# A change to a kernel

A Trainium2 kernel in raw Bass. Each change is traced through the code before it is run; then its result is given, and at the end why.

## The inputs

From the reference program:

~~~python
kernel_name = 'mk_decoder_postln_d1_seqx_r4_51a430'
~~~

The reference program's inputs, by name, type and shape:

~~~text
x: float32 [4, 1024, 256]
ctx_1024: float32 [4, 154, 256]
L0_attn_W_in: float32 [1024, 256]
L0_attn_conv_w: float32 [512, 1, 4]
L0_attn_conv_b: float32 [512]
L0_attn_W_x: float32 [33, 512]
L0_attn_A_log: float32 [512, 16]
L0_attn_D_param: float32 [512]
L0_attn_W_dt: float32 [512, 1]
L0_attn_b_dt: float32 [512]
L0_attn_W_out: float32 [256, 512]
L0_xattn_Wq: float32 [256, 16, 16]
L0_xattn_Wk: float32 [256, 16, 16]
L0_xattn_Wv: float32 [256, 16, 16]
L0_xattn_bq: float32 [16, 16]
L0_xattn_bk: float32 [16, 16]
L0_xattn_bv: float32 [16, 16]
L0_xattn_Wo: float32 [16, 16, 256]
L0_xattn_bo: float32 [256]
L0_ffn_gate_W: float32 [256, 4]
L0_ffn_gate_b: float32 [4]
L0_ffn_W1: float32 [4, 256, 256]
L0_ffn_b1: float32 [4, 256]
L0_ffn_g1: float32 [4, 256]
L0_ffn_be1: float32 [4, 256]
L0_ffn_W2: float32 [4, 256, 256]
L0_ffn_b2: float32 [4, 256]
L0_ffn_g2: float32 [4, 256]
L0_ffn_be2: float32 [4, 256]
~~~

## The kernel

This version passes the check below. Parts that the changes do not touch are left out, as marked.

~~~python
import concourse.bass as bass
from concourse import mybir
from contextlib import ExitStack
import numpy as np
F32 = mybir.dt.float32
BF16 = mybir.dt.bfloat16
ALU = mybir.AluOpType
ACT = mybir.ActivationFunctionType
AX = mybir.AxisListType
P = 128
BATCH, L, DM = 4, 1024, 256
DI, NS, TAPS = 512, 16, 4
CT = DI // P
KT = DM // P
HALF = 512
TT = L // P
TC = 256
HALO = TAPS - 1
CPB = L // TC
NCH = BATCH * CPB
CTT = TC // P
PARTS = 3
BC = 2 * NS
# ... lines 24 to 30 stand in the diff
HG = P // BLK
G = NH // HG
SM = P
# ... lines 34 to 40 stand in the diff
        def sem(name):
# ... lines 42 to 48 stand in the diff
        negA = sb("negA", [P, CT * NS])
        diag_D = sb("diag_D", [P, CT, P])
        sel_bc_sb = sb("sel_bc_sb", [PARTS * BC, NS, P], BF16)
# ... lines 52 to 61 stand in the diff
        c_bc = sb("c_bc", [P, 2, NS, TC])
        decay = sb("decay", [P, RING, CT, TC])
        state = sb("state", [P, RING, CT, TC])
        state_c = sb("state_c", [P, RING, CT, TC])
# ... lines 66 to 73 stand in the diff
        var = sb("var", [P, CTT])
        lnv = sb("lnv", [P, CTT])
        rstd = sb("rstd", [P, CTT])
# ... lines 77 to 92 stand in the diff
        s_cb = [[sem(f"s_cb{q}{h}") for h in range(2)] for q in range(2)]
        s_x1 = [sem(f"s_x1{q}") for q in range(2)]
        s_cst = sem("s_cst")
# ... lines 96 to 109 stand in the diff
        s_dt = sem("s_dt")
        s_u = sem("s_u")
# ... lines 112 to 115 left out
        s_carry = sem("s_carry")
# ... lines 117 to 122 stand in the diff
        s_mv = sem("s_mv")
# ... lines 124 to 126 left out
        def at(i, per, more=0):
            b, r = i
            return r * per + more if b is None else b * (CPB * per) + (r * per + more)
        def shift(i, n):
            return (i[0], i[1] + n)
        def is_first(i):
            return i[0] is None and i[1] == 0
# ... lines 134 to 137 left out
        def tokens(i, more=0, count=TC):
# ... lines 139 to 149 left out
        def _(sp):
# ... lines 151 to 158 left out
            def load_c(k):
# ... lines 160 to 164 left out
                sp.wait_ge(s_y, count)
                for h in range(2):
                    n = NS // 2
                    sp.dma_start(c_bc[:, q, h * n:(h + 1) * n, :],
                                 c_dram[bass.ds(at(k, NS, h * n), n), :].partition_broadcast(P)).then_inc(s_cb[q][h], 16)
# ... lines 170 to 176 stand in the diff
                if settle:
                    store_x1(shift(i, -2))
                    sp.wait_ge(s_x1[i[1] % 2], loads(shift(i, -2)))
                    load_res(i)
            def store_x1(k):
# ... lines 182 to 190 stand in the diff
            sp.dma_start(ident_sb[:, :], ident).then_inc(s_const, 16)
            sp.dma_start(w_out_sb[:, :, :], w_out.rearrange("(k p) n -> p k n", p=P)).then_inc(s_const, 16)
# ... lines 193 to 196 left out
            for dst, src in ahead:
                sp.dma_start(dst, src).then_inc(s_ahead, 16)
            turns(sp, turn)
            store_x1((None, NCH - 2))
            store_x1((None, NCH - 1))
            sp.wait_ge(s_x1[0], 16 * NCH // 2)
# ... lines 203 to 235 stand in the diff
                last.then_inc(s_proj, 1)
            def step_row(k):
# ... lines 238 to 252 stand in the diff
                nc.tensor.matmul(w_ps[:, 0:DM], ident_sb[:, :], res[:, k[1] % 2, t, :], start=False, stop=True)\
# ... lines 254 to 260 stand in the diff
            def add_state(i, n):
# ... lines 262 to 285 stand in the diff
                    elif prepare:
# ... lines 287 to 289 left out
                    elif finish:
                        add_state(last, NS + n - LAG)
                    for place, what in work:
# ... lines 293 to 343 stand in the diff
                nc.scalar.activation(dt_sb[:, k[1] % 2, j, :], w_ps[:, 0:TC], ACT.Abs,
                                     scale=col("W_dt", j), bias=col("b_dt", j)).then_inc(s_abs, 1)
                nc.scalar.activation(relu[:, j, :], w_ps[:, 0:TC], ACT.Relu,
                                     scale=col("W_dt", j), bias=col("b_dt", j)).then_inc(s_abs, 1)
            def softplus(k):
# ... lines 349 to 357 stand in the diff
            def normalise(k):
                act.wait_ge(s_nw, at(k, 7, 7))
                for t in range(CTT):
                    tile = res[:, k[1] % 2, t, :]
                    nc.scalar.activation(tile, tile, ACT.Identity, scale=rstd[:, t:t + 1],
                                         bias=shift_sb[:, t:t + 1]).then_inc(s_norm, 1)
            def guess(k):
                act.wait_ge(s_nw, at(k, 7, 1))
                nc.scalar.activation(lnv[:, :], var[:, :], ACT.Ln).then_inc(s_ln, 1)
                act.wait_ge(s_ln, at(k, 2, 1))
                nc.scalar.activation(rstd[:, :], lnv[:, :], ACT.Exp, scale=-0.5).then_inc(s_ln, 1)
            def step(i, n):
                for j in range(CT):
                    if j == 0:
                        if n == 0:
                            act.wait_ge(s_dt, at(i, 1, 1))
                        act.wait_ge(s_scan, at(i, NS * CT, n * CT + CT))
                        if n >= RING or not is_first(i):
                            nc.scalar.activation(carry[:, (n - RING) % NS, :], state[:, n % RING, :, TC - 1],
                                                 ACT.Copy).then_inc(s_carry, 1)
# ... lines 378 to 395 stand in the diff
                        if place == n:
# ... lines 397 to 422 stand in the diff
                q = k[1] % 2
                pool.wait_ge(s_sp, at(k, 2, 2))
                nc.gpsimd.tensor_tensor(dt_sb[:, q, :, :], dt_sb[:, q, :, :], relu[:, :, :], ALU.add).then_inc(s_dt, 1)
            def make_u(k):
# ... lines 427 to 436 stand in the diff
                nc.gpsimd.tensor_tensor(mean[:, :], stats[:, :, 1], stats[:, :, 4], ALU.add).then_inc(s_mv, 1)
                nc.gpsimd.tensor_tensor(newt[:, :], stats[:, :, 1], stats[:, :, 4], ALU.subtract).then_inc(s_mv, 1)
                nc.gpsimd.tensor_tensor(var[:, :], stats[:, :, 2], stats[:, :, 5], ALU.add).then_inc(s_mv, 1)
# ... lines 440 to 448 left out
            def newton(k):
# ... lines 450 to 456 left out
                nc.gpsimd.tensor_tensor(newt[:, :], one_half, newt[:, :], ALU.subtract).then_inc(s_nw, 1)
                pool.wait_ge(s_nw, at(k, 7, 5))
                nc.gpsimd.tensor_tensor(rstd[:, :], rstd[:, :], newt[:, :], ALU.mult).then_inc(s_nw, 1)
# ... lines 460 to 473 stand in the diff
                    pool.wait_ge(s_scan, at(i, NS * CT, (RING + n + 1) * CT))
                    pool.wait_ge(s_sum, at(i, NS, n + 1))
                    nc.gpsimd.tensor_tensor(state_c[:, n % RING, :, :], state[:, n % RING, :, :],
# ... lines 477 to 481 left out
            for c, value in enumerate((0.5, 1.5, 1.0 / DM, LN_EPS, -0.5)):
                nc.gpsimd.memset(coef[:, c, :], value).then_inc(s_coef, 1)
            half, one_half, per_dm, eps, minus_half = (coef[:, c, :] for c in range(5))
# ... lines 485 to 536 stand in the diff
                nc.vector.bn_stats(stats[:, t, :], res[:, q, t, :]).then_inc(s_st, 1)
# ... lines 538 to 561 left out
            def step(i, n, prepare, between):
# ... lines 563 to 568 left out
                elif prepare:
                    make_bu(shift(i, 1), 0, 0)
                between(4 * n + 2)
# ... lines 572 to 589 stand in the diff
                            what()
                for n in range(NS):
# ... lines 592 to 627 stand in the diff
        def sb(name, shape, dt=F32):
            return ctx.enter_context(nc.sbuf_tensor(name, shape, dt))
        def sem(name):
# ... lines 631 to 637 stand in the diff
        xa = sb("xa", [P, TT, DM])
        xt = sb("xt", [P, TT, DM])
        x1T = sb("x1T_sb", [P, KT, L])
        xT = sb("xT2_sb", [P, KT, L])
# ... lines 642 to 674 left out
        s_const = sem("a_const")
        s_prep = sem("a_prep")
        s_split = sem("a_split")
# ... lines 678 to 703 left out
        s_r = sem("a_r")
# ... lines 705 to 709 left out
        s_gate = sem("a_gate")
# ... lines 711 to 731 left out
# ... lines 732 to 738 stand in the diff
# ... lines 739 to 741 left out
        def _(sp):
            def load_x1(b, dst, ready):
                sp.dma_start(dst, x1[bass.ds(b * L, L), :].rearrange("(t p) n -> p t n", p=P)).then_inc(ready, 16)
            def load_ctx(b):
                sp.dma_start(ctx_sb[:, :, :], ctxT[:, bass.ds(b * S, S)].rearrange("(k p) n -> p k n", p=P)).then_inc(s_ctx, 16)
            load_ctx(0)
# ... lines 748 to 753 stand in the diff
                if more:
                    sp.wait_ge(s_xt, b * TRB + TRB)
                    load_x1(b + 1, stage, s_stage)
                    sp.wait_ge(s_kv, b * 3 + 3)
# ... lines 758 to 858 left out
                def project(t, groups):
                    for g in groups:
                        last = nc.tensor.matmul(ps[:, t % 4, 0:DM], oT[:, g, t * P:(t + 1) * P], wo_sb[:, g, :],
                                                start=g == 0, stop=g == G - 1)
                    if g == G - 1:
                        last.then_inc(s_proj, 1)
# ... lines 865 to 967 left out
            def guess(b, n):
                cols = TT if n in (0, NORMS - 1) else TG * E
                act.wait_ge(s_nw, b * NWB + 5 * n + 1)
                nc.scalar.activation(lnv[:, 0:cols], var[:, 0:cols], ACT.Ln).then_inc(s_ln, 1)
                act.wait_ge(s_ln, b * LNB + 2 * n + 1)
                nc.scalar.activation(rstd[:, 0:cols], lnv[:, 0:cols], ACT.Exp, scale=-0.5).then_inc(s_ln, 1)
# ... lines 974 to 1074 left out
        def _(dve):
# ... lines 1076 to 1091 left out
            def newton(b, n):
                cols, at = COUNTS[n], b * NWB + 5 * n
                v, r, w = var[:, 0:cols], rstd[:, 0:cols], newt[:, 0:cols]
                dve.wait_ge(s_ln, b * LNB + 2 * n + 2)
                nc.vector.tensor_tensor(w, r, r, ALU.mult).then_inc(s_nw, 1)
                dve.wait_ge(s_nw, at + 2)
                nc.vector.tensor_tensor(w, w, v, ALU.mult).then_inc(s_nw, 1)
                dve.wait_ge(s_nw, at + 3)
                nc.vector.tensor_scalar(w, w, -0.5, 1.5, ALU.mult, ALU.add).then_inc(s_nw, 1)
                dve.wait_ge(s_nw, at + 4)
                nc.vector.tensor_tensor(r, r, w, ALU.mult).then_inc(s_nw, 1)
                dve.wait_ge(s_nw, at + 5)
# ... lines 1104 to 1149 left out
            def normalise(n, scales, done):
                for i in range(TG):
                    for e in range(E):
                        c = i * E + e
                        tile = big[:, n, i, e * DM:(e + 1) * DM]
                        last = nc.vector.tensor_scalar(tile, tile, mean[:, c:c + 1], scales[:, c:c + 1],
                                                       ALU.subtract, ALU.mult)
                    last.then_inc(done, 1)
# ... lines 1158 to 1295 left out
            dve.wait_ge(s_split, 5)
            nc.vector.tensor_copy(brow[2 * BLK:3 * BLK, :], left[2 * BLK:3 * BLK, :]).then_inc(s_split, 1)
            dve.wait_ge(s_split, 6)
            maxima(0)
# ... lines 1300 to 1306 stand in the diff
    channels = lambda a: a.rearrange("(k p) n -> p k n", p=P)
    with ExitStack() as ctx:
        ident_sb = ctx.enter_context(nc.sbuf_tensor("ident_sb", [P, P], F32))
        s_ahead = ctx.enter_context(nc.semaphore("s_ahead"))
        w, ahead = {}, []
        for name, shape, source in (
                ("wq", [P, KT, G * P], channels(wq)), ("bqk", [P, 2 * G], bqk), ("wk", [P, KT, G * P], channels(wk)),
                ("wv", [P, KT, G * P], channels(wv)), ("bv", [P, G * P], bv.partition_broadcast(P)),
                ("swap", [P, P], swap), ("wo", [P, G, DM], channels(wo)), ("w1", [P, KT, E * DM], channels(w1)),
# ... lines 1316 to 1327 stand in the diff
    for q in range(PARTS):
        for n in range(NS):
            sel_bc[BC * q + n, n, :] = one
    sel_p = np.zeros((PROJ, P), np.float32)
    sel_p[PROJ - 1] = 1
    swap = np.zeros((P, P), np.float32)
# ... lines 1334 to 1337 left out
    ones3 = np.zeros((3 * BLK, P), np.uint16)
    ones3[0::BLK] = one
    before = np.tri(E, k=-1, dtype=np.float32).reshape(E * E)
    return dict(ident=np.eye(P, dtype=np.float32), sel_bc=sel_bc, sel_p=sel_p, swap=swap, ones3=ones3, before=before)
def _layout(inputs):
    f32 = np.float32
    attn = lambda n: np.asarray(inputs["L0_attn_" + n])
    xatt = lambda n: np.asarray(inputs["L0_xattn_" + n])
    ffn = lambda n: np.asarray(inputs["L0_ffn_" + n])
    per_channel = lambda a: a.reshape(CT, P, -1).transpose(1, 0, 2).reshape(P, -1)
    def heads(w, spare=0):
# ... lines 1349 to 1352 left out
# ... lines 1353 to 1360 stand in the diff
    wo[0, HD] = xatt("bo")
# ... lines 1362 to 1368 stand in the diff
        bqk=np.concatenate([heads(xatt("bq")).reshape(G, P).T, heads(xatt("bk"), 1).reshape(G, P).T], 1),
        bv=heads(xatt("bv"), HD),
        w1=ffn("W1").transpose(1, 0, 2).reshape(DM, E * DM), w2=ffn("W2").reshape(E * DM, DM),
# ... lines 1372 to 1378 stand in the diff
    from concourse.bass_utils import run_bass_kernel_spmd
# ... lines 1380 to 1382 left out
    for name in _ARGS:
        a = np.ascontiguousarray(data[name])
        arrays["in_" + name] = a
        args.append(nc.dram_tensor("in_" + name, a.shape, mybir.dt.from_np(a.dtype), kind="ExternalInput").ap())
# ... lines 1387 to 1390 left out
~~~

## The check

Each version is built for the chip and then run in the instruction-level simulator with its race detector on. The run must end, and the outputs must be finite and agree with the reference within bounds. A version can fail by a data race, a semaphore race, a deadlock, NaN or inf, wrong values, a read of memory that it has not written, or a refusal by the build. The simulator fills memory that was never written with NaN and refuses most reads of bytes that still belong to an earlier tile.

## Change 1, to the kernel above

~~~diff
--- before.py
+++ after.py
@@ -24,7 +24,8 @@
 PROJ = PARTS * BC + 1
 LN_EPS = 1e-5
 PAR = {"A_log": (0, NS), "conv_w": (64, TAPS), "conv_b": (80, 1), "D": (84, 1), "W_dt": (88, 1), "b_dt": (92, 1)}
-PAR_COLS = 96
+MASKS = 96
+PAR_COLS = 98
 NL = L // HALF
 NH, HD, S = 16, 16, 154
 BLK = 32
@@ -34,7 +35,7 @@
 SR = S - SM
 E = 4
 TG = 4
-def mamba_block(nc, x, xT, w_in, w_x, w_out, par, ident_sb, ident, sel_bc, sel_p, c_dram, x1, ahead, s_ahead):
+def mamba_block(nc, x, xT, w_in, cw, w_x, w_out, par, ident_sb, ident, sel_bc, sel_p, c_dram, x1, ahead, s_ahead):
     with ExitStack() as ctx:
         def sb(name, shape, dt=F32):
             return ctx.enter_context(nc.sbuf_tensor(name, shape, dt))
@@ -42,7 +43,8 @@
             return ctx.enter_context(nc.semaphore(name))
         RING = 4
         LAG = 2
-        w_in_sb = sb("w_in_sb", [P, KT, 2 * DI])
+        w_conv = sb("w_conv", [P, TAPS, KT, DI])
+        w_gate = sb("w_gate", [P, KT, DI])
         w_x_sb = sb("w_x_sb", [P, CT, PROJ])
         w_out_sb = sb("w_out_sb", [P, CT, DM])
         par_sb = sb("par_sb", [P, PAR_COLS])
@@ -52,10 +54,7 @@
         sel_p_sb = sb("sel_p_sb", [PROJ, P])
         xT_sb = sb("xT_sb", [P, 2, KT, HALO + TC])
         xs = sb("xs", [P, 2, CT, TC])
-        x_raw = sb("x_raw", [P, CT, HALO + TC])
-        tnh = sb("tnh", [P, CT, TC])
-        tnh_z = sb("tnh_z", [P, CT, TC])
-        gate = sb("gate", [P, 2, CT, TC])
+        gate = sb("gate", [P, 2, CTT, DI])
         relu = sb("relu", [P, CT, TC])
         dt_sb = sb("dt_sb", [P, 2, CT, TC])
         u_sb = sb("u_sb", [P, 2, CT, TC])
@@ -66,8 +65,11 @@
         carry = sb("carry", [P, NS, CT])
         rest = sb("rest", [PARTS * BC, TC])
         proj = sb("proj", [PROJ, 2, TC])
+        lead = sb("lead", [PARTS * BC, TC], BF16)
         parts = sb("parts", [PARTS * BC, 2, TC], BF16)
-        y_sb = sb("y_sb", [P, CT, TC])
+        yg = sb("yg", [P, CTT, DI])
+        y_sb = sb("y_sb", [P, CTT, DI])
+        zc = y_sb
         res = sb("res", [P, 2, CTT, DM])
         stats = sb("stats", [P, CTT, 6])
         mean = sb("mean", [P, CTT])
@@ -77,16 +79,21 @@
         newt = sb("newt", [P, CTT])
         shift_sb = sb("shift_sb", [P, CTT])
         coef = sb("coef", [P, 5, CTT])
+        w_conv_raw = state_c[:, 0, :, :].rearrange("p a b -> p (a b)").rearrange("p (k n) -> p k n", k=KT)
+        cw_sb = state_c[:, 1:3, :, :].rearrange("p r a b -> p (r a b)").rearrange("p (t n) -> p t n", t=TAPS)
         def bank(name, n=1):
             return ctx.enter_context(nc.psum_tensor(name, [P, n * HALF], F32))
         b_ps = [bank("b_ps0"), bank("b_ps1")]
         bu_ps = [bank(f"bu_ps{k}") for k in range(3)]
-        y_ps = bank("y_ps", 2)
+        y_ps = bank("y_ps", CTT)
         w_ps = bank("w_ps")
         def col(name, j, k=0):
             first, per = PAR[name]
             return par_sb[:, first + j * per + k:first + j * per + k + 1]
         s_in_w = sem("s_in_w")
+        s_gate_w = sem("s_gate_w")
+        s_par_in = sem("s_par_in")
+        s_wc = sem("s_wc")
         s_const = sem("s_const")
         s_xT = [sem(f"s_xT{q}") for q in range(2)]
         s_res = [sem(f"s_res{q}") for q in range(2)]
@@ -96,14 +103,14 @@
         s_par = sem("s_par")
         s_coef = sem("s_coef")
         s_in = sem("s_in")
-        s_conv0 = sem("s_conv0")
-        s_conv = sem("s_conv")
-        s_tanh = sem("s_tanh")
+        s_xc = sem("s_xc")
+        s_zc = sem("s_zc")
         s_silu = sem("s_silu")
         s_gate = sem("s_gate")
         s_proj = sem("s_proj")
         s_projc = sem("s_projc")
         s_split = sem("s_split")
+        s_lead = sem("s_lead")
         s_step = sem("s_step")
         s_abs = sem("s_abs")
         s_sp = sem("s_sp")
@@ -117,6 +124,8 @@
         s_sc = sem("s_sc")
         s_sum = sem("s_sum")
         s_y = sem("s_y")
+        s_yb = sem("s_yb")
+        s_yc = sem("s_yc")
         s_out = sem("s_out")
         s_r = sem("s_r")
         s_st = sem("s_st")
@@ -170,7 +179,7 @@
             def turn(i, prepare, finish, settle):
                 k = shift(i, 1)
                 if i[0] is not None or i[1] + 2 < NCH:
-                    sp.wait_ge(s_in, at(i, 6, 6))
+                    sp.wait_ge(s_in, at(i, 4, 4))
                     load_xT(shift(i, 2))
                 if prepare:
                     load_c(k)
@@ -182,9 +191,12 @@
                 q = k[1] % 2
                 sp.wait_ge(s_norm, at(k, CTT, 2 * CTT))
                 sp.dma_start(x1[tokens(k), :].rearrange("(t p) n -> p t n", p=P), res[:, q, :, :]).then_inc(s_x1[q], 16)
-            sp.dma_start(w_in_sb[:, :, :], w_in.rearrange("(k p) n -> p k n", p=P)).then_inc(s_in_w, 16)
+            w_halves = w_in.rearrange("(k p) (h n) -> p k h n", p=P, h=2)
+            sp.dma_start(w_conv_raw[:, :, :], w_halves[:, :, 0, :]).then_inc(s_in_w, 16)
+            sp.dma_start(cw_sb[:, :, :], cw.partition_broadcast(P)).then_inc(s_in_w, 16)
             load_xT((None, 0))
-            sp.dma_start(par_sb[:, :], par).then_inc(s_in_w, 16)
+            sp.dma_start(par_sb[:, :], par).then_inc(s_par_in, 16)
+            sp.dma_start(w_gate[:, :, :], w_halves[:, :, 1, :]).then_inc(s_gate_w, 16)
             sp.dma_start(w_x_sb[:, :, :], w_x.rearrange("(k p) n -> p k n", p=P)).then_inc(s_const, 16)
             sp.dma_start(sel_p_sb[:, :], sel_p).then_inc(s_const, 16)
             sp.dma_start(sel_bc_sb[:, :, :], sel_bc.bitcast(BF16)).then_inc(s_const, 16)
@@ -203,33 +215,38 @@
             sp.wait_ge(s_x1[1], 16 * NCH // 2)
         @block.tensor
         def _(pe):
-            def x_tile(k, j):
-                q, skip = k[1] % 2, HALO if k[1] % CPB == 0 else 0
+            def conv(k, j):
+                q, first = k[1] % 2, k[1] % CPB == 0
                 if j == 0:
                     pe.wait_ge(s_xT[q], loads(k))
                     if not is_first(k):
                         pe.wait_ge(s_abs, at(k, 2 * CT, 0))
                         pe.wait_ge(s_r, at(k, CTT, 0))
+                elif j == 2:
+                    pe.wait_ge(s_xc, at(k, CT, 2))
+                at_col = (j % 2) * TC
+                for back in range(TAPS):
+                    skip = back if first else 0
+                    for c in range(KT):
+                        last = nc.tensor.matmul(w_ps[:, at_col + skip:at_col + TC],
+                                                w_conv[:, TAPS - 1 - back, c, j * P:(j + 1) * P],
+                                                xT_sb[:, q, c, HALO + skip - back:HALO + TC - back],
+                                                start=back == 0 and c == 0, stop=back == TAPS - 1 and c == KT - 1,
+                                                skip_group_check=True)
+                if j % 2:
+                    last.then_inc(s_in, 1)
+            def z_tile(k, t):
+                if t == 0:
+                    pe.wait_ge(s_xc, at(k, CT, CT))
                 else:
-                    pe.wait_ge(s_conv0, at(k, 2 * CT, 2 * j))
+                    pe.wait_ge(s_zc, at(k, CTT, t))
                 for c in range(KT):
-                    last = nc.tensor.matmul(w_ps[:, skip:HALO + TC], w_in_sb[:, c, j * P:(j + 1) * P],
-                                            xT_sb[:, q, c, skip:HALO + TC], start=c == 0, stop=c == KT - 1)
-                last.then_inc(s_in, 1)
-            def z_pair(k, h):
-                if h == 0:
-                    pe.wait_ge(s_conv0, at(k, 2 * CT, 2 * CT))
-                else:
-                    pe.wait_ge(s_gate, at(k, 2, 1))
-                for e in range(2):
-                    m = CT + 2 * h + e
-                    for c in range(KT):
-                        last = nc.tensor.matmul(w_ps[:, e * TC:(e + 1) * TC], w_in_sb[:, c, m * P:(m + 1) * P],
-                                                xT_sb[:, k[1] % 2, c, HALO:HALO + TC], start=c == 0, stop=c == KT - 1)
+                    last = nc.tensor.matmul(w_ps[:, :], xT_sb[:, k[1] % 2, c, HALO + t * P:HALO + (t + 1) * P],
+                                            w_gate[:, c, :], start=c == 0, stop=c == KT - 1)
                 last.then_inc(s_in, 1)
             def project(k):
                 pe.wait_ge(s_silu, at(k, 1, 1))
-                pe.wait_ge(s_gate, at(k, 2, 2))
+                pe.wait_ge(s_zc, at(k, CTT, CTT))
                 for j in range(CT):
                     last = nc.tensor.matmul(w_ps[0:PROJ, 0:TC], w_x_sb[:, j, :], xs[:, k[1] % 2, j, :],
                                             start=j == 0, stop=j == CT - 1)
@@ -238,15 +255,25 @@
                 pe.wait_ge(s_projc, at(k, 2, 2))
                 nc.tensor.matmul(w_ps[:, 0:TC], sel_p_sb[:, :], proj[:, k[1] % 2, :], start=True, stop=True)\
                   .then_inc(s_step, 1)
-            def out_tile(k, t):
+            def y_back(k, t):
                 if t == 0:
                     more = k[0] is not None or k[1] + 2 < NCH
                     pe.wait_ge(s_y, at(k, 16, 48))
                     pe.wait_ge(s_abs, at(k, 2 * CT, 6 * CT) if more else 2 * CT * NCH)
+                    if not more:
+                        pe.wait_ge(s_r, at(k, CTT, 2 * CTT))
                 else:
-                    pe.wait_ge(s_r, at(k, CTT, 2 * CTT + 1))
+                    pe.wait_ge(s_yc, at(k, CTT, t))
                 for j in range(CT):
-                    nc.tensor.matmul(w_ps[:, 0:DM], y_sb[:, j, t * P:(t + 1) * P], w_out_sb[:, j, :],
+                    last = nc.tensor.transpose(w_ps[:, j * P:(j + 1) * P], yg[:, t, j * P:(j + 1) * P], ident_sb[:, :])
+                last.then_inc(s_yb, 1)
+            def out_tile(k, t):
+                if t == 0:
+                    pe.wait_ge(s_yc, at(k, CTT, CTT))
+                else:
+                    pe.wait_ge(s_r, at(k, CTT, 2 * CTT + t))
+                for j in range(CT):
+                    nc.tensor.matmul(w_ps[:, 0:DM], y_sb[:, t, j * P:(j + 1) * P], w_out_sb[:, j, :],
                                      start=j == 0, stop=False)
                 if t == 0:
                     pe.wait_ge(s_res[k[1] % 2], loads(k))
@@ -254,7 +281,7 @@
                   .then_inc(s_out, 1)
             def b_row(i, n):
                 if n == 0:
-                    pe.wait_ge(s_split, at(i, 5, 5))
+                    pe.wait_ge(s_split, at(i, 2, 2))
                 pe.wait_ge(s_bu, at(i, 2 * NS, 2 * n + 2))
                 nc.tensor.matmul(b_ps[n % 2][:, 0:TC], sel_bc_sb[:, n, :], parts[:, i[1] % 2, :], start=True, stop=True)\
                   .then_inc(s_b, 1)
@@ -262,24 +289,29 @@
                 if n == 0:
                     pe.wait_ge(s_y, at(i, 16, 32))
                 if n == 1:
+                    for t in range(CTT):
+                        for j in range(CT):
+                            nc.tensor.matmul(y_ps[:, t * DI + j * P:t * DI + (j + 1) * P],
+                                             xs[:, i[1] % 2, j, t * P:(t + 1) * P], diag_D[:, j, :],
+                                             start=False, stop=False, skip_group_check=True)
+                pe.wait_ge(s_sc, at(i, NS, RING + n + 1))
+                for t in range(CTT):
                     for j in range(CT):
-                        nc.tensor.matmul(y_ps[:, j * TC:(j + 1) * TC], diag_D[:, j, :], xs[:, i[1] % 2, j, :],
-                                         start=False, stop=False, skip_group_check=True)
-                pe.wait_ge(s_sc, at(i, NS, RING + n + 1))
-                for h in range(2):
-                    last = nc.tensor.matmul(y_ps[:, h * HALF:(h + 1) * HALF], ident_sb[:, :],
-                                            state_c[:, n % RING, 2 * h:2 * h + 2, :],
-                                            start=n == 0, stop=n == NS - 1)
+                        last = nc.tensor.matmul(y_ps[:, t * DI + j * P:t * DI + (j + 1) * P],
+                                                state_c[:, n % RING, j, t * P:(t + 1) * P], ident_sb[:, :],
+                                                start=n == 0 and j == 0, stop=n == NS - 1, is_transpose=True,
+                                                skip_group_check=True)
                 last.then_inc(s_sum, 1)
             def turn(i, prepare, finish, settle):
                 k, last = shift(i, 1), shift(i, -1)
                 work = []
                 if prepare:
-                    work += [(0, lambda: x_tile(k, 0)), (1, lambda: x_tile(k, 1)), (2, lambda: x_tile(k, 2)),
-                             (3, lambda: x_tile(k, 3)), (4, lambda: z_pair(k, 0)), (6, lambda: z_pair(k, 1)),
-                             (8, lambda: project(k)), (8, lambda: step_row(k))]
+                    work += [(0, lambda: conv(k, 0)), (1, lambda: conv(k, 1)), (3, lambda: conv(k, 2)),
+                             (4, lambda: conv(k, 3)), (5, lambda: z_tile(k, 0)), (6, lambda: z_tile(k, 1)),
+                             (8, lambda: project(k)), (9, lambda: step_row(k))]
                 if finish:
-                    work += [(11, lambda: out_tile(last, 0)), (12, lambda: out_tile(last, 1))]
+                    work += [(11, lambda: y_back(last, 0)), (12, lambda: y_back(last, 1)),
+                             (13, lambda: out_tile(last, 0)), (14, lambda: out_tile(last, 1))]
                 for n in range(NS):
                     if n + 2 < NS:
                         b_row(i, n + 2)
@@ -293,51 +325,58 @@
                         if place == n:
                             what()
             pe.sem_inc(s_r, 2 * CTT)
-            pe.wait_ge(s_in_w, 2 * 16)
+            pe.wait_ge(s_wc, TAPS)
             first = (None, 0)
             for j in range(CT):
-                x_tile(first, j)
-            z_pair(first, 0)
-            z_pair(first, 1)
+                conv(first, j)
+            pe.wait_ge(s_gate_w, 16)
+            for t in range(CTT):
+                z_tile(first, t)
             pe.wait_ge(s_const, 5 * 16)
             project(first)
             step_row(first)
             b_row(first, 0)
             b_row(first, 1)
-            pe.wait_ge(s_par, 3 + CT)
+            pe.wait_ge(s_par, 2 + CT)
             turns(pe, turn)
+            last = (None, NCH - 1)
             for n in range(NS - LAG, NS):
-                add_state((None, NCH - 1), n)
-            out_tile((None, NCH - 1), 0)
-            out_tile((None, NCH - 1), 1)
+                add_state(last, n)
+            for t in range(CTT):
+                y_back(last, t)
+            for t in range(CTT):
+                out_tile(last, t)
         @block.scalar
         def _(act):
-            def first_tap(k, j):
-                act.wait_ge(s_in, at(k, 6, j + 1))
-                if j == 0 and (k[0] is not None or k[1] >= 2):
+            def take_conv(k, h):
+                act.wait_ge(s_in, at(k, 4, h + 1))
+                if h == 0 and (k[0] is not None or k[1] >= 2):
                     act.wait_ge(s_sum, at(k, NS, RING + 2 - 2 * NS))
-                if not is_first(k):
-                    act.wait_ge(s_conv, at(k, 3 * CT, 3 * (j + 1 - CT)))
-                skip = HALO if k[1] % CPB == 0 else 0
-                nc.scalar.activation(x_raw[:, j, skip:], w_ps[:, skip:HALO + TC], ACT.Copy).then_inc(s_conv0, 1)
-                nc.scalar.activation(xs[:, k[1] % 2, j, :], w_ps[:, HALO:HALO + TC], ACT.Identity,
-                                     scale=col("conv_w", j, TAPS - 1), bias=col("conv_b", j)).then_inc(s_conv0, 1)
-            def tanh_x(k):
-                act.wait_ge(s_conv, at(k, 3 * CT, 3 * CT))
-                if not is_first(k):
-                    act.wait_ge(s_silu, at(k, 1, 0))
-                nc.scalar.activation(tnh[:, :, :], xs[:, k[1] % 2, :, :], ACT.Tanh).then_inc(s_tanh, 1)
-                act.wait_ge(s_tanh, at(k, 4, 2))
-                nc.scalar.activation(tnh[:, :, :], tnh[:, :, :], ACT.Copy, bias=1.0).then_inc(s_tanh, 1)
-            def tanh_z(k, h):
-                if h == 0:
-                    nc.scalar.preload_act_table_set("exp_and_others")
-                act.wait_ge(s_in, at(k, 6, CT + h + 1))
-                nc.scalar.activation(tnh_z[:, 2 * h:2 * h + 2, :], w_ps[:, :], ACT.Tanh, scale=0.5).then_inc(s_tanh, 1)
+                for e in range(2):
+                    j = 2 * h + e
+                    nc.scalar.activation(xs[:, k[1] % 2, j, :], w_ps[:, e * TC:(e + 1) * TC], ACT.Identity,
+                                         bias=col("conv_b", j)).then_inc(s_xc, 1)
+            def take_z(k, t):
+                act.wait_ge(s_in, at(k, 4, 2 + t + 1))
+                nc.scalar.activation(zc[:, t, :], w_ps[:, :], ACT.Copy).then_inc(s_zc, 1)
+            def silus(k):
+                q = k[1] % 2
+                nc.scalar.preload_act_table_set("silu_and_others")
+                act.wait_ge(s_xc, at(k, CT, CT))
+                nc.scalar.activation(xs[:, q, :, :], xs[:, q, :, :], ACT.Silu).then_inc(s_silu, 1)
+                act.wait_ge(s_zc, at(k, CTT, CTT))
+                act.wait_ge(s_y, at(k, 16, 16))
+                nc.scalar.activation(gate[:, q, :, :], zc[:, :, :], ACT.Silu).then_inc(s_gate, 1)
+                nc.scalar.preload_act_table_set("natural_log_exp_and_others")
             def copies(k):
                 act.wait_ge(s_proj, at(k, 1, 1))
                 nc.scalar.activation(proj[:, k[1] % 2, :], w_ps[0:PROJ, 0:TC], ACT.Copy).then_inc(s_projc, 1)
-                nc.scalar.activation(parts[:, k[1] % 2, :], w_ps[0:PARTS * BC, 0:TC], ACT.Copy).then_inc(s_projc, 1)
+                nc.scalar.activation(lead[:, :], w_ps[0:PARTS * BC, 0:TC], ACT.Identity,
+                                     scale=par_sb[0:PARTS * BC, MASKS:MASKS + 1]).then_inc(s_projc, 1)
+            def next_lead(k):
+                act.wait_ge(s_split, at(k, 2, 1))
+                nc.scalar.activation(lead[:, :], rest[:, :], ACT.Identity,
+                                     scale=par_sb[0:PARTS * BC, MASKS + 1:MASKS + 2]).then_inc(s_lead, 1)
             def terms(k, j):
                 if j == 0:
                     act.wait_ge(s_step, at(k, 1, 1))
@@ -349,9 +388,11 @@
                 d = dt_sb[:, k[1] % 2, :, :]
                 act.wait_ge(s_abs, at(k, 2 * CT, 2 * CT))
                 nc.scalar.activation(d, d, ACT.Exp, scale=-1.0).then_inc(s_sp, 1)
-                nc.scalar.preload_act_table_set("natural_log_exp_and_others")
                 act.wait_ge(s_sp, at(k, 2, 1))
                 nc.scalar.activation(d, d, ACT.Ln, bias=1.0).then_inc(s_sp, 1)
+            def take_y_back(k, t):
+                act.wait_ge(s_yb, at(k, CTT, t + 1))
+                nc.scalar.activation(y_sb[:, t, :], w_ps[:, :], ACT.Copy).then_inc(s_yc, 1)
             def take_sum(k, t):
                 act.wait_ge(s_out, at(k, CTT, t + 1))
                 nc.scalar.activation(res[:, k[1] % 2, t, :], w_ps[:, 0:DM], ACT.Copy).then_inc(s_r, 1)
@@ -378,18 +419,19 @@
                     nc.scalar.activation(decay[:, n % RING, j, :], dt_sb[:, i[1] % 2, j, :], ACT.Exp,
                                          scale=negA[:, j * NS + n:j * NS + n + 1]).then_inc(s_decay, 1)
             def turn(i, prepare, finish, settle):
-                k = shift(i, 1)
+                k, last, old = shift(i, 1), shift(i, -1), shift(i, -2)
                 work = []
+                if settle:
+                    work += [(0, lambda: take_sum(old, 0)), (1, lambda: take_sum(old, 1)), (5, lambda: guess(old)),
+                             (9, lambda: normalise(old))]
                 if prepare:
-                    work += [(3, lambda: first_tap(k, 0)), (4, lambda: first_tap(k, 1)), (5, lambda: first_tap(k, 2)),
-                             (6, lambda: first_tap(k, 3)), (7, lambda: tanh_z(k, 0)), (7, lambda: tanh_x(k)),
-                             (9, lambda: tanh_z(k, 1)), (12, lambda: copies(k)), (12, lambda: terms(k, 0)),
-                             (12, lambda: terms(k, 1)), (12, lambda: terms(k, 2)), (12, lambda: terms(k, 3)),
-                             (12, lambda: softplus(k))]
-                if settle:
-                    work += [(2, lambda: guess(shift(i, -2))), (8, lambda: normalise(shift(i, -2)))]
+                    work += [(4, lambda: take_conv(k, 0)), (7, lambda: take_conv(k, 1)), (8, lambda: take_z(k, 0)),
+                             (9, lambda: take_z(k, 1)), (10, lambda: silus(k)), (11, lambda: copies(k)),
+                             (12, lambda: terms(k, 0)), (12, lambda: terms(k, 1)), (12, lambda: terms(k, 2)),
+                             (12, lambda: terms(k, 3)), (13, lambda: softplus(k)),
+                             (13, lambda: next_lead(k))]
                 if finish:
-                    work += [(14, lambda: take_sum(shift(i, -1), 0)), (15, lambda: take_sum(shift(i, -1), 1))]
+                    work += [(14, lambda: take_y_back(last, 0)), (15, lambda: take_y_back(last, 1))]
                 for n in range(NS):
                     step(i, n)
                     for place, what in work:
@@ -397,26 +439,31 @@
                             what()
             act.sem_inc(s_scan, RING * CT)
             act.sem_inc(s_y, 32)
-            act.wait_ge(s_in_w, 2 * 16)
+            act.wait_ge(s_par_in, 16)
             nc.scalar.activation(negA[:, :], par_sb[:, 0:CT * NS], ACT.Exp).then_inc(s_par, 1)
-            act.wait_ge(s_par, 3)
-            first = (None, 0)
-            for j in range(CT):
-                first_tap(first, j)
-            tanh_z(first, 0)
-            tanh_x(first)
-            tanh_z(first, 1)
+            first, last = (None, 0), (None, NCH - 1)
+            take_conv(first, 0)
+            take_conv(first, 1)
+            for t in range(CTT):
+                take_z(first, t)
+            silus(first)
             copies(first)
             for j in range(CT):
                 terms(first, j)
             softplus(first)
+            next_lead(first)
+            act.wait_ge(s_par, 2)
             turns(act, turn)
-            guess((None, NCH - 2))
-            normalise((None, NCH - 2))
             for t in range(CTT):
-                take_sum((None, NCH - 1), t)
-            guess((None, NCH - 1))
-            normalise((None, NCH - 1))
+                take_sum(shift(last, -1), t)
+            guess(shift(last, -1))
+            normalise(shift(last, -1))
+            for t in range(CTT):
+                take_y_back(last, t)
+            for t in range(CTT):
+                take_sum(last, t)
+            guess(last)
+            normalise(last)
         @block.gpsimd
         def _(pool):
             def make_dt(k):
@@ -427,10 +474,15 @@
                 q = k[1] % 2
                 pool.wait_ge(s_dt, at(k, 1, 1))
                 nc.gpsimd.tensor_tensor(u_sb[:, q, :, :], dt_sb[:, q, :, :], xs[:, q, :, :], ALU.mult).then_inc(s_u, 1)
-            def silu_x(k):
-                pool.wait_ge(s_tanh, at(k, 4, 3))
-                nc.gpsimd.tensor_tensor(xs[:, k[1] % 2, :, :], xs[:, k[1] % 2, :, :], tnh[:, :, :], ALU.mult)\
-                  .then_inc(s_silu, 1)
+            def split(k, step):
+                q = k[1] % 2
+                if step == 0:
+                    pool.wait_ge(s_projc, at(k, 2, 2))
+                    nc.gpsimd.tensor_tensor(rest[:, :], proj[0:PARTS * BC, q, :], lead[:, :], ALU.subtract)\
+                      .then_inc(s_split, 1)
+                else:
+                    pool.wait_ge(s_lead, at(k, 1, 1))
+                    nc.gpsimd.tensor_tensor(parts[:, q, :], rest[:, :], lead[:, :], ALU.subtract).then_inc(s_split, 1)
             def variance(k):
                 pool.wait_ge(s_norm, at(k, CTT, CTT))
                 pool.wait_ge(s_st, at(k, CTT, CTT))
@@ -460,14 +512,13 @@
                 pool.wait_ge(s_nw, at(k, 7, 6))
                 nc.gpsimd.tensor_tensor(shift_sb[:, :], mean[:, :], rstd[:, :], ALU.mult).then_inc(s_nw, 1)
             def turn(i, prepare, finish, settle):
-                k, last, q = shift(i, 1), shift(i, -1), i[1] % 2
+                k, old, q = shift(i, 1), shift(i, -2), i[1] % 2
                 work = []
+                if settle:
+                    work += [(2, lambda: variance(old)), (4, lambda: newton(old))]
                 if prepare:
-                    work += [(6, lambda: silu_x(k)), (11, lambda: make_dt(k)), (12, lambda: make_u(k))]
-                if settle:
-                    work.append((2, lambda: newton(shift(i, -2))))
-                if finish:
-                    work.append((14, lambda: variance(last)))
+                    work += [(9, lambda: split(k, 0)), (11, lambda: split(k, 1)), (11, lambda: make_dt(k)),
+                             (12, lambda: make_u(k))]
                 for n in range(NS):
                     if n % (NS // 2) == 0:
                         pool.wait_ge(s_cb[q][n // (NS // 2)], loads(i))
@@ -485,52 +536,25 @@
             pool.sem_inc(s_sum, RING)
             pool.sem_inc(s_norm, CTT)
             pool.wait_ge(s_coef, 5)
+            first, last = (None, 0), (None, NCH - 1)
+            split(first, 0)
+            split(first, 1)
+            make_dt(first)
+            make_u(first)
             turns(pool, turn)
-            newton((None, NCH - 2))
-            variance((None, NCH - 1))
-            newton((None, NCH - 1))
+            for k in (shift(last, -1), last):
+                variance(k)
+                newton(k)
         @block.vector
         def _(dve):
-            def tap(k, j, back):
-                if back == 1:
-                    dve.wait_ge(s_conv0, at(k, 2 * CT, 2 * j + 2))
-                else:
-                    dve.wait_ge(s_conv, at(k, 3 * CT, 3 * j + back - 1))
-                skip = back if k[1] % CPB == 0 else 0
-                out = xs[:, k[1] % 2, j, skip:TC]
-                nc.vector.scalar_tensor_tensor(out=out, in0=x_raw[:, j, HALO + skip - back:HALO + TC - back],
-                                               scalar=col("conv_w", j, TAPS - 1 - back), in1=out,
-                                               op0=ALU.mult, op1=ALU.add).then_inc(s_conv, 1)
-            def gate_z(k, h):
-                if h == 0 and (k[0] is not None or k[1] >= 2):
-                    dve.wait_ge(s_y, at(k, 16, 16))
-                dve.wait_ge(s_tanh, at(k, 4, 3 * h + 1))
-                nc.vector.scalar_tensor_tensor(out=gate[:, k[1] % 2, 2 * h:2 * h + 2, :].rearrange("p j n -> p (j n)"),
-                                               in0=tnh_z[:, 2 * h:2 * h + 2, :].rearrange("p j n -> p (j n)"), scalar=1.0,
-                                               in1=w_ps[:, :], op0=ALU.add, op1=ALU.mult).then_inc(s_gate, 1)
-            def split(k, step):
-                q = k[1] % 2
-                mid, low = slice(BC, 2 * BC), slice(2 * BC, 3 * BC)
-                if step == 0:
-                    dve.wait_ge(s_projc, at(k, 2, 2))
-                    nc.vector.tensor_tensor(rest[:, :], proj[0:PARTS * BC, q, :], parts[:, q, :], ALU.subtract)\
-                      .then_inc(s_split, 1)
-                elif step == 1:
-                    dve.wait_ge(s_split, at(k, 5, 1))
-                    nc.vector.tensor_copy(parts[mid, q, :], rest[mid, :]).then_inc(s_split, 1)
-                    nc.vector.tensor_copy(parts[low, q, :], rest[low, :]).then_inc(s_split, 1)
-                elif step == 2:
-                    dve.wait_ge(s_split, at(k, 5, 3))
-                    nc.vector.tensor_tensor(rest[low, :], rest[low, :], parts[low, q, :], ALU.subtract).then_inc(s_split, 1)
-                else:
-                    dve.wait_ge(s_split, at(k, 5, 4))
-                    nc.vector.tensor_copy(parts[low, q, :], rest[low, :]).then_inc(s_split, 1)
             def take_y(k):
                 q = k[1] % 2
                 dve.wait_ge(s_sum, at(k, NS, RING + NS))
-                nc.vector.scalar_tensor_tensor(out=y_sb[:, :, :].rearrange("p j n -> p (j n)"), in0=y_ps[:, :], scalar=0.5,
-                                               in1=gate[:, q, :, :].rearrange("p j n -> p (j n)"),
-                                               op0=ALU.mult, op1=ALU.mult).then_inc(s_y, 16)
+                dve.wait_ge(s_gate, at(k, 1, 1))
+                if not is_first(k):
+                    dve.wait_ge(s_yb, at(k, CTT, 0))
+                nc.vector.tensor_tensor(yg[:, :, :], y_ps[:, :].rearrange("p (t n) -> p t n", t=CTT), gate[:, q, :, :],
+                                        ALU.mult).then_inc(s_y, 16)
             def moments(k, t):
                 q = k[1] % 2
                 dve.wait_ge(s_r, at(k, CTT, 2 * CTT + t + 1))
@@ -572,18 +596,12 @@
                 scans(i, n, 1)
                 between(4 * n + 3)
             def turn(i, prepare, finish, settle):
-                k, last = shift(i, 1), shift(i, -1)
+                last, old = shift(i, -1), shift(i, -2)
                 work = []
-                if prepare:
-                    for j in range(CT):
-                        for back in (1, 2, 3):
-                            work.append((4 * j + 7 + back, lambda j=j, back=back: tap(k, j, back)))
-                    work += [(4 * 7, lambda: gate_z(k, 0)), (4 * 8 + 3, lambda: gate_z(k, 1))]
-                    for m in range(4):
-                        work.append((4 * 10 + 1 + m, lambda m=m: split(k, m)))
                 if finish:
-                    work += [(4 * 2 + 1, lambda: take_y(last)),
-                             (4 * 13 + 2, lambda: moments(last, 0)), (4 * 14 + 3, lambda: moments(last, 1))]
+                    work += [(4 * 2 + 1, lambda: take_y(last))]
+                if settle:
+                    work += [(4 * 0 + 3, lambda: moments(old, 0)), (4 * 1 + 3, lambda: moments(old, 1))]
                 def between(place):
                     for p, what in work:
                         if p == place:
@@ -592,36 +610,24 @@
                     step(i, n, prepare, between)
             dve.sem_inc(s_bu, 4)
             dve.sem_inc(s_sc, RING)
+            dve.wait_ge(s_in_w, 2 * 16)
+            for tap in range(TAPS - 1, -1, -1):
+                nc.vector.tensor_tensor(w_conv[:, tap, :, :], w_conv_raw[:, :, :],
+                                        cw_sb[:, tap, :].unsqueeze(1).to_broadcast([P, KT, DI]), ALU.mult).then_inc(s_wc, 1)
             dve.wait_ge(s_par, 1)
             nc.vector.tensor_scalar(negA[:, :], negA[:, :], -1.0, None, ALU.mult).then_inc(s_par, 1)
-            first_col, end_col = PAR["conv_w"][0], PAR["D"][0]
-            nc.vector.tensor_scalar(par_sb[:, first_col:end_col], par_sb[:, first_col:end_col], 0.5, None,
-                                    ALU.mult).then_inc(s_par, 1)
-            dve.wait_ge(s_par, 3)
-            first = (None, 0)
-            for j in range(CT):
-                for back in (1, 2, 3):
-                    tap(first, j, back)
-            gate_z(first, 0)
-            dve.wait_ge(s_tanh, 3)
-            nc.vector.tensor_tensor(xs[:, 0, :, :], xs[:, 0, :, :], tnh[:, :, :], ALU.mult).then_inc(s_silu, 1)
-            gate_z(first, 1)
-            for m in range(4):
-                split(first, m)
             dve.wait_ge(s_const, 5 * 16)
             for j in range(CT):
                 nc.vector.tensor_scalar(diag_D[:, j, :], ident_sb[:, :], col("D", j), None, ALU.mult).then_inc(s_par, 1)
-            dve.wait_ge(s_sp, 2)
-            nc.vector.tensor_tensor(dt_sb[:, 0, :, :], dt_sb[:, 0, :, :], relu[:, :, :], ALU.add).then_inc(s_dt, 1)
-            dve.wait_ge(s_dt, 1)
-            nc.vector.tensor_tensor(u_sb[:, 0, :, :], dt_sb[:, 0, :, :], xs[:, 0, :, :], ALU.mult).then_inc(s_u, 1)
+            first, last = (None, 0), (None, NCH - 1)
             make_bu(first, 0, 0)
             turns(dve, turn)
-            last = (None, NCH - 1)
+            for t in range(CTT):
+                moments(shift(last, -1), t)
             take_y(last)
             for t in range(CTT):
                 moments(last, t)
-def attn_ffn_block(nc, x1, ctxT, ident_sb, w, ahead, s_ahead, be2, bias_rows, before, out):
+def attn_ffn_block(nc, x1, ctxT, ident_sb, w, ahead, s_ahead, g2, be2, bias_rows, before, out):
     U = G * NL
     NT = TT // TG
     with ExitStack() as ctx:
@@ -631,7 +637,8 @@
             return ctx.enter_context(nc.semaphore(name))
         wq_sb, wk_sb, wv_sb, wo_sb, w1_sb, w2_sb = (w[n] for n in ("wq", "wk", "wv", "wo", "w1", "w2"))
         bqk_sb, bv_sb, swap_sb, gw_sb, gb_sb = (w[n] for n in ("bqk", "bv", "swap", "gw", "gb"))
-        lnp_sb, g2_sb, ones3_sb = (w[n] for n in ("lnp", "g2", "ones3"))
+        lnp_sb, ones3_sb = (w[n] for n in ("lnp", "ones3"))
+        g2_sb = sb("g2_sb", [P, E * DM])
         be2_sb = sb("be2_sb", [P, E * DM])
         before_sb = sb("before_sb", [P, E * E])
         brow = sb("brow", [3 * BLK, 2 * E * DM], BF16)
@@ -732,7 +739,7 @@
         NMB = 6 * NORMS
         KVB, GDB, ACB = 1 + 3 * HG, 12, TT * (E + 1)
         block = ctx.enter_context(nc.Block())
-        LOADS = 2
+        LOADS = 3
         SHARED = 1
         def turns(eng, turn):
             with eng.Fori(0, BATCH - 1) as b:
@@ -748,6 +755,7 @@
             load_x1(0, stage, s_stage)
             sp.dma_start(big[0:3 * BLK, 1, 0:2, :], bias_rows.rearrange("q (a n) -> q a n", a=2)).then_inc(s_brow, 16)
             load_x1(0, xa[:, :, :], s_x)
+            sp.dma_start(g2_sb[:, :], g2.partition_broadcast(P)).then_inc(s_const, 16)
             sp.dma_start(be2_sb[:, :], be2.partition_broadcast(P)).then_inc(s_const, 16)
             sp.dma_start(before_sb[:, :], before.partition_broadcast(P)).then_inc(s_const, 16)
             def turn(b, more):
@@ -1300,7 +1308,7 @@
             subtract_maxima(0)
             dve.wait_ge(s_const, LOADS * 16)
             turns(dve, turn)
-def decoder_block(nc, x, xT, w_in, w_x, w_out, par, ident, sel_bc, sel_p, ctxT, wq, wk, wv, wo, bqk, bv, swap,
+def decoder_block(nc, x, xT, w_in, cw, w_x, w_out, par, ident, sel_bc, sel_p, ctxT, wq, wk, wv, wo, bqk, bv, swap,
                   w1, w2, gw, gb, lnp, bias_rows, ones3, g2, be2, before, out):
     c_dram = nc.dram_tensor("c_scratch", (NCH * NS, TC), F32).ap()
     x1 = nc.dram_tensor("x1_scratch", (BATCH * L, DM), F32).ap()
@@ -1316,12 +1324,11 @@
                 ("w2", [P, E * KT, DM], channels(w2)), ("gw", [P, KT, E], channels(gw)),
                 ("gb", [P, E], gb.partition_broadcast(P)),
                 ("lnp", [P, 2 * E * KT], lnp),
-                ("g2", [P, E * DM], g2.partition_broadcast(P)),
                 ("ones3", [3 * BLK, P], ones3.bitcast(BF16))):
             w[name] = ctx.enter_context(nc.sbuf_tensor(name + "_sb", shape, BF16 if name == "ones3" else F32))
             ahead.append((w[name][tuple(slice(None) for _ in shape)], source))
-        mamba_block(nc, x, xT, w_in, w_x, w_out, par, ident_sb, ident, sel_bc, sel_p, c_dram, x1, ahead, s_ahead)
-        attn_ffn_block(nc, x1, ctxT, ident_sb, w, ahead, s_ahead, be2, bias_rows, before, out)
+        mamba_block(nc, x, xT, w_in, cw, w_x, w_out, par, ident_sb, ident, sel_bc, sel_p, c_dram, x1, ahead, s_ahead)
+        attn_ffn_block(nc, x1, ctxT, ident_sb, w, ahead, s_ahead, g2, be2, bias_rows, before, out)
 def _constants():
     one = 0x3F80
     sel_bc = np.zeros((PARTS * BC, NS, P), np.uint16)
@@ -1353,8 +1360,10 @@
         return o.reshape(w.shape[:-2] + (NH * BLK,))
     x = np.asarray(inputs["x"]).reshape(BATCH * L, DM)
     par = np.zeros((P, PAR_COLS), f32)
-    par[:, 0:PAR_COLS] = np.concatenate([per_channel(attn(n)) for n in
+    par[:, 0:MASKS] = np.concatenate([per_channel(attn(n)) for n in
                                          ("A_log", "conv_w", "conv_b", "D_param", "W_dt", "b_dt")], 1)
+    for q in range(1, PARTS):
+        par[q * BC:, MASKS + q - 1] = 1
     w_x = attn("W_x").T
     wo = np.zeros((NH, BLK, DM), f32)
     wo[:, :HD] = xatt("Wo")
@@ -1362,7 +1371,7 @@
     bias_rows = np.zeros((3 * BLK, 2 * E * DM), f32)
     bias_rows[0::BLK] = np.concatenate([ffn("b1").reshape(-1), ffn("b2").reshape(-1)])
     return dict(
-        x=x, xT=x.T, w_in=attn("W_in").T,
+        x=x, xT=x.T, w_in=attn("W_in").T, cw=attn("conv_w")[:, 0, :].T,
         w_x=np.concatenate([w_x[:, :BC]] * PARTS + [w_x[:, BC:]], 1), w_out=attn("W_out").T, par=par,
         ctxT=np.asarray(inputs["ctx_1024"]).reshape(BATCH * S, DM).T,
         wq=heads(xatt("Wq")), wk=heads(xatt("Wk")), wv=heads(xatt("Wv")), wo=wo.reshape(NH * BLK, DM),
@@ -1372,7 +1381,7 @@
         gw=ffn("gate_W"), gb=ffn("gate_b"),
         lnp=np.concatenate([ffn("g1").reshape(E * KT, P).T, ffn("be1").reshape(E * KT, P).T], 1),
         bias_rows=bias_rows, g2=ffn("g2").reshape(-1), be2=ffn("be2").reshape(-1), **_constants())
-_ARGS = ["x", "xT", "w_in", "w_x", "w_out", "par", "ident", "sel_bc", "sel_p", "ctxT", "wq", "wk", "wv", "wo",
+_ARGS = ["x", "xT", "w_in", "cw", "w_x", "w_out", "par", "ident", "sel_bc", "sel_p", "ctxT", "wq", "wk", "wv", "wo",
          "bqk", "bv", "swap", "w1", "w2", "gw", "gb", "lnp", "bias_rows", "ones3", "g2", "be2", "before"]
 def kernel(**inputs):
     import concourse.bacc as bacc
~~~

### Trace

1. Hunks in order.
- `MASKS`, `PAR_COLS` 98; signature gains `cw`.
- `w_in_sb` gives way to `w_conv` and `w_gate`; `x_raw`, `tnh`, `tnh_z` go; `gate` becomes token-major; `lead`, `yg` and alias `zc = y_sb` appear.
- `w_conv_raw`, `cw_sb` view `state_c` slots 0 and 1-2.
- Semaphores: `s_conv0`, `s_conv`, `s_tanh` go; `s_gate_w`, `s_par_in`, `s_wc`, `s_xc`, `s_zc`, `s_lead`, `s_yb`, `s_yc` come.
- SP: `s_in` is 4 per chunk; new weight loads.
- PE: `conv`, `z_tile`, `y_back`, transposing `add_state`, new places.
- ACT: `take_conv`, `take_z`, `silus`, masked `lead`, `take_y_back`; `take_sum` moves a turn later.
- Pool: `split`, and `variance`/`newton` in the settle turn. DVE: taps, gate and split go; builds `w_conv`; `moments` is later.
- `g2_sb` moves into the second block, `LOADS = 3`; host data gains `cw` and masks.

2. Space. Inner tensors in bytes: weights 16384+4096+1552+4096; par 392, negA 256, diag_D 2048, sel_bc 4096, sel_p 512; xT_sb 4144, xs 8192, gate 8192, relu 4096, dt 8192, u 8192; c_bc 32768; three rings 49152; carry 256, rest 1024, proj 2048, lead 512, parts 1024; yg, y_sb, res 12288; small ones about 150. Sum about 173660. Outer weights with ident: about 36240. Total about 209900 against about 212800 usable, before small padding. It fits by about 3 KB, and net growth is only some 470 bytes. PSUM is 2+3+2+1 = 8 banks.

3. Setup. `w_conv_raw` needs 2*512 = 1024 floats, one slot; `cw_sb` 4*512 = 2048, two slots. DVE waits `s_in_w` 32, all of both DMAs. PE waits `s_wc` 4. Does Pool overwrite the views early? Its `state_c` write waits a scan, which DVE issues after the four products. Closed. `par_sb` is read by ACT after `s_par_in` 16; DVE's diag_D follows `s_par >= 1`, after ACT's read of par.

4. `conv` arithmetic. Tap `TAPS-1-back` multiplies the input shifted by `back`; at a sequence start `skip = back` drops missing tokens, and back 0 writes the full range first. j odd starts at column 256 and clears the bits of the whole bank, but j even has finished, and bits are cleared, not data. j=2 waits `s_xc` 2, the readers of both halves. `s_in` counts 1, 2 for conv and 3, 4 for z, matching `h + 1` and `2 + t + 1`; SP waits 4(i+1). Bias is in full and `Silu` replaces the halved tanh form, so removal of the 0.5 factors is consistent.

5. w_ps hand-overs. conv(k,0) waits `s_abs` 8k and `s_r` 2k. With preset 4, 2k means take_sum through chunk k-3, which ACT does in the same turn, places 0 and 1. z_tile 0 waits `s_xc` 4, z_tile 1 one `s_zc`, project both, step_row two `s_projc`, y_back(last,0) `s_abs` 8(i+2), the terms of k. y_back 1 and out_tile 0 wait `s_yc`; out_tile 1 waits `s_r` for take_sum 0. Last turn: y_back(14,0) waits abs 128 and `s_r` 32, real 28, take_sum(13). y_back(15,0) waits 34, real 30, take_sum(14). All readers are covered.

6. Can the cross-turn wait deadlock? PE at place 14 waits take_sum(last,0), after ACT step(i+1,0). That step needs scan (i,12) and `s_dt` of k. b_row(i,15) and add_state(i,12) were issued earlier, and the DVE scan needs only `state_c` 8. It proceeds. PE at 13 waits ACT place 15: scan 11, available. PE at 8 waits ACT place 10: scan 6, available; `silus` waits `s_y` 16k+16, real 16(k-1), take_y(last), in DVE step 2. Pool at 11 waits `s_lead` from ACT 13, which needs scan 9, whose slot was freed by state_c 5. Softplus precedes next_lead but waits on nothing from Pool's held work. Pool newton at 4 waits ACT guess at 5: scan 1. No cycle. The conv after the turn change waits take_sum(old,1) at ACT place 1, scan (i,13). Fine.

7. Alias `zc`/`y_sb`. take_y_back overwrites zc after gate's Silu read: it waits `s_yb`, PE waited `s_abs` of k, which ACT raised after that Silu. The next take_z waits `s_in`, raised by PE after out_tile; matmuls complete in program order per the Trainium skill's TensorE page. Closed both ways. yg is rewritten after `s_yb` 2k.

8. y_ps. Each t is one 512-float bank; `start=n == 0 and j == 0` clears the bank's bits once, so j 1-3 overwrite at n=0 and later rows add. The diag_D product at n=1 yields tokens by channels, matching. Is a transposing fp32 matmul allowed to accumulate? The Trainium skill's PSUM page says never-accumulate for 1- and 2-byte transposes, and that an fp32 transpose sets its bits; whether it then adds is not stated outright. This stays a residual risk. add_state(i,0) waits `s_y` real 16i, take_y(i-1). `yg` multiplies PSUM by one SBUF input, legal.

9. Split by masks. Rows 0-31: lead 0, parts = bf16(proj). Rows 32-63: lead = high, parts = bf16(residue). Rows 64-95: residue twice. Correct three parts. lead(k+1) is rewritten after project(k+1), behind b_row(k,0) on PE, which saw `s_split` 2k+2. parts and rest follow the same chain. GpSimd touches SBUF only.

10. Normalisation. moments(k) waits only `s_r`; does it overwrite stats still read by variance(k-1)? take_sum(k,0) follows ACT's normalise(k-1), which waited `s_nw` of k-1, hence after variance. After the turns the order is take_sum(14), guess, normalise, take_sum(15): same. variance waits `s_norm` 2k+2, real 2k. res is reloaded after store_x1.

11. xs reuse: take_conv waits `s_sum`, real 16(k-2)+2, past the diag_D product. make_u is earlier in that chain. gate reuse waits `s_y`.

12. `g2_sb` is loaded on `s_const`, and DVE waits `LOADS * 16` = 48; its readers' lines are left out. Semaphores grow by five.

13. Weighing: no race, cycle or bad count was found. The riskiest new accesses are the accumulating fp32 transposes into y_ps, supported by the single start per bank and the bits an fp32 transpose sets, and the `zc` alias, closed by `pe.wait_ge(s_abs, ...)`. The forecast is a pass, with wrong values next.

Verdict before the run: it passes the check (chance of passing: 79 in 100).

### Result

The version passed the check. It also gave the right result on a Trainium2 chip.

## Why change 1 passed

A near version failed with a semaphore race:

~~~text
SemaphoreRace: DVE (I-5257) waits for semaphore $101 s_in_w >= 32, which can be met by SP (I-52) (incremented it to 16), SP (I-53) (incremented it to 32) and also by SP (I-53) (incremented it to 32), SP (I-55) (incremented it to 48): on hardware the wait may pass after either.
~~~

From that version to this one (the hunks that bear on the fault; 11 others are left out):

~~~diff
--- before.py
+++ after.py
@@ -91,4 +93,5 @@
         s_in_w = sem("s_in_w")
         s_gate_w = sem("s_gate_w")
+        s_par_in = sem("s_par_in")
         s_wc = sem("s_wc")
         s_const = sem("s_const")
@@ -192,5 +196,5 @@
             sp.dma_start(cw_sb[:, :, :], cw.partition_broadcast(P)).then_inc(s_in_w, 16)
             load_xT((None, 0))
-            sp.dma_start(par_sb[:, :], par).then_inc(s_in_w, 16)
+            sp.dma_start(par_sb[:, :], par).then_inc(s_par_in, 16)
             sp.dma_start(w_gate[:, :, :], w_halves[:, :, 1, :]).then_inc(s_gate_w, 16)
             sp.dma_start(w_x_sb[:, :, :], w_x.rearrange("(k p) n -> p k n", p=P)).then_inc(s_const, 16)
@@ -430,5 +440,5 @@
             act.sem_inc(s_scan, RING * CT)
             act.sem_inc(s_y, 32)
-            act.wait_ge(s_in_w, 3 * 16)
+            act.wait_ge(s_par_in, 16)
             nc.scalar.activation(negA[:, :], par_sb[:, 0:CT * NS], ACT.Exp).then_inc(s_par, 1)
             first, last = (None, 0), (None, NCH - 1)
~~~

The easiest place to break was the start. DVE builds `w_conv` from `w_conv_raw` and `cw_sb` after `dve.wait_ge(s_in_w, 2 * 16)`. Here only those two loads raise `s_in_w`, so 32 is its full total and means both have landed.

In the near version `sp.dma_start(par_sb[:, :], par).then_inc(s_in_w, 16)` raised the same semaphore to 48. The message says 32 could be met by I-52 with I-53, or by I-53 with I-55; I-55 is likely the `par` load. The wait could then pass without one weight load. This version moves `par` to `s_par_in`, and ACT waits `act.wait_ge(s_par_in, 16)` instead of `3 * 16`.

The rule is in the message and in the Trainium skill's DMA page: DMAs need not complete in issue order, and the part increments of several DMAs on one semaphore can fill a threshold. A partial total of loads in flight together therefore names no particular load. The damage on a chip in the near version was not run.

The view of `state_c` is safe too: Pool's first write there waits for a scan that DVE issues after the four products. In the mask split only ACT writes `lead`: `s_split` holds the rewrite in `next_lead` until Pool's first subtraction has read it, and `s_lead` holds Pool's second subtraction until that rewrite is done.

The trace in hindsight. The forecast was right. Step 3 decided it: "DVE waits `s_in_w` 32, all of both DMAs" is exactly what separates this version from the near one, though the trace did not say that `par` on the same semaphore would break it. The recount agrees on about 173660 and about 209900 bytes, 472 bytes of growth, 8 banks, `s_r` 32 with 28 real for chunk 14, and five more semaphores.

Step 8 left open whether an fp32 transpose adds into PSUM; the right result on the chip settles that for this use. Step 12 rested on left-out readers of `g2_sb`; the pass shows no fault there.

To carry over. When loads share a semaphore, compare each wait with the total of all increments that are ordered neither after the wait nor after the increments it counts: a wait below that total does not name which DMAs have landed, so each load on that semaphore must be counted by the wait, or be ordered after the wait or after the increments it counts, or else raise another semaphore.
